# A change to a kernel

A Trainium2 kernel in raw Bass. Each change is traced through the code before it is run; then its result is given, and at the end why.

## The inputs

From the reference program:

~~~python
kernel_name = 'mk_perceiver_d1_seqx_r4_5a2f39'
~~~

The reference program's inputs, by name, type and shape:

~~~text
x: float32 [2, 256, 512]
ctx_2048: float32 [2, 4096, 512]
itok_BxS_0_1023: int32 [2, 256]
L0_xattn_W_kvc: float32 [512, 128]
L0_xattn_W_dq: float32 [512, 192]
L0_xattn_W_uq: float32 [192, 2048]
L0_xattn_W_qr: float32 [192, 1024]
L0_xattn_W_uk: float32 [128, 2048]
L0_xattn_W_kr: float32 [128, 64]
L0_xattn_W_uv: float32 [128, 2048]
L0_xattn_W_o: float32 [2048, 512]
L0_attn_Wq: float32 [512, 1024]
L0_attn_Wk: float32 [512, 512]
L0_attn_Wv: float32 [512, 512]
L0_attn_Wo: float32 [1024, 512]
L0_ffn_w_gate: float32 [1408, 512]
L0_ffn_w_up: float32 [1408, 512]
L0_ffn_w_down: float32 [512, 1408]
L0_ffn_up_reorder_index: int32 [512]
L0_ffn_down_reorder_index: int32 [1408]
~~~

## The kernel

This version passes the check below. Parts that the changes do not touch are left out, as marked.

~~~python
from contextlib import ExitStack
import numpy as np
import concourse.bass as bass
from concourse import mybir
F32 = mybir.dt.float32
BF16 = mybir.dt.bfloat16
I32 = mybir.dt.int32
U32 = mybir.dt.uint32
ALU = mybir.AluOpType
ACT = mybir.ActivationFunctionType
AX = mybir.AxisListType
P = 128
B, S, D = 2, 256, 512
LK = 4096
NT = B * S // P
TPB = S // P
DC = D // P
H, HD, KVC, QC, R = 16, 128, 128, 192, 64
QLO, QHI = P, QC - P
LOOKBACK = 8
WIN = LOOKBACK + 1
GQ = P // H
NG = P // GQ
GK = WIN * GQ
GN = 96
XSCALE = 1.0 / float(np.sqrt(np.float32(HD + R)))
NEG = -1e30
NH, NKV, AD = 16, 8, 64
REP = NH // NKV
SOFTCAP = 50.0
ASCALE = 256.0 ** -0.5
VW = 96
FI = 1408
NB = FI // P
FCH = [(0, 3), (3, 3), (6, 3), (9, 2)]
NCH = len(FCH)
FW = 3 * P
NPC = NB + D // P
FP8_MAX = 448.0
EPS = 1e-5
HG = 4
QUANT = [[(0, 1), (1, 1), (2, 1)], [(3, 1), (4, 1), (5, 2)], [(7, 1), (8, 1), (9, 2)], [(11, 1), (12, 1), (13, 3)]]
class Slot:
    def __init__(self, t, free, done, read):
        self.t, self.free, self.done, self.read = t, free, done, read
class Banks:
    def __init__(self, tensors, done, read):
        self.tensors, self.done, self.read = tensors, done, read
        self.n, self.n_done, self.n_read = 0, [0] * len(tensors), [0] * len(tensors)
        self.slots = {}
    def take(self, key):
        assert key not in self.slots, key
        i = self.n % len(self.tensors)
        self.n += 1
        free = (self.read[i], self.n_read[i])
        self.n_done[i] += 1
        self.n_read[i] += 1
        s = Slot(self.tensors[i], free, (self.done[i], self.n_done[i]), (self.read[i], self.n_read[i]))
        self.slots[key] = s
        return s
class Own:
    def __init__(self, sem):
        self.sem, self.n = sem, 0
    def inc(self, ins):
        self.n += 1
        ins.then_inc(self.sem, 1)
def on_act(kind, i):
    return i % 2 == 0
def chunk(i):
    return FCH[i][0] * P, FCH[i][1] * P
class Arena:
    def __init__(self, nc, at):
        self.nc, self.at = nc, at
    def put(self, name, shape, dt=F32):
        size = int(np.prod(shape[1:])) * (2 if dt == BF16 else 4)
        t = self.nc.alloc_sbuf_tensor_at(name, shape, dt, offset=self.at)
        self.at += (size + 31) // 32 * 32
        return t
def build(nc, a, out):
    with ExitStack() as es:
        T, A, V, G, SP = nc.tensor, nc.scalar, nc.vector, nc.gpsimd, nc.sync
        def sem(name):
            return es.enter_context(nc.semaphore(name))
        banks = Banks([es.enter_context(nc.psum_tensor(f"ps{i}", [P, 512], F32)) for i in range(7)],
                      [sem(f"s_ps_done{i}") for i in range(7)], [sem(f"s_ps_read{i}") for i in range(7)])
        obank = Banks([es.enter_context(nc.psum_tensor("psO", [P, 512], F32))], [sem("s_po_done")], [sem("s_po_read")])
        at, ot_at = banks.slots, obank.slots
        m = Arena(nc, (nc.sbuf_base + 31) // 32 * 32)
        ident, identb = m.put("ident", [P, P]), m.put("identb", [P, P], BF16)
# ... lines 90 to 93 left out
        seg, beg, upos, bstart = (m.put(n, [P, NT]) for n in ("seg", "beg", "upos", "bstart"))
        idxc, idxr, di = m.put("idxc", [P, NT], I32), m.put("idxr", [P, NT], I32), m.put("di", [P, NB], I32)
        wsc = m.put("wsc", [P, 2 * NB + D // P])
        wst = [m.put(f"wst{i}", [P, 6]) for i in range(2)]
        at_rows = m.at
        cg, rt = m.put("cg", [P, WIN * D]), m.put("rt", [P, WIN * 2 * R])
        at_quant = m.at
        wr = [m.put(f"wr{i}", [P, FI]) for i in range(2)]
        wm, wb = m.put("wm", [P, FI], BF16), m.put("wb", [P, FI], BF16)
        at_fold = m.at
        g_lo, g_hi = m.put("g_lo", [P, H * KVC]), m.put("g_hi", [P, H * KVC])
        at_vo = m.at
# ... lines 106 to 113 left out
        kc, kr = m.put("kc", [P, NG * GK + GN - GK]), m.put("kr", [P, NG * GK + GN - GK])
        rtT, kn = m.put("rtT", [P, WIN * P]), m.put("kn", [P, NG * KVC])
# ... lines 116 to 118 left out
        qa, qr, qn, oc = (m.put(n, [P, P * H]) for n in ("qa", "qr", "qn", "oc"))
# ... lines 120 to 143 left out
        qT, kT = m.put("qT", [P, NH * S]), m.put("kT", [P, NKV * S])
# ... lines 145 to 151 left out
        TU = 2
# ... lines 153 to 162 left out
        qrows = nc.dram_tensor("q_rows", (FI, 2 * D), BF16).ap()
        qdown = nc.dram_tensor("q_down", (D, FI), BF16).ap()
        scales = nc.dram_tensor("q_scales", (2 * NB + D // P, P), F32).ap()
        ld = {n: sem("s_ld_" + n) for n in (
            "ident", "segi", "bstart", "pat", "wdq", "x1", "tab", "wkvc", "wkr", "wqr", "wq", "wk", "wv", "wao", "tri", "cg", "rt", "di",
            "qwg", "qwu", "qwd", "wsg", "wsu", "wsd")}
        ld_w = [{n: sem(f"s_ld_{n}{s}") for n in ("uq_lo", "uq_hi", "uk", "uv", "wo")} for s in range(2)]
        ld_wr, ld_wd = [sem(f"s_ld_wr{i}") for i in range(2)], [sem(f"s_ld_wd{i}") for i in range(2)]
        put_wb, put_sc = sem("s_put_wb"), sem("s_put_sc")
        stored = [sem(f"s_stored{u}") for u in range(TU)]
        s_half, s_var, s_rstd, s_hN = sem("s_half"), sem("s_var"), sem("s_rstd"), sem("s_hN")
        s_idx, s_eg, s_zero, s_msk, s_qn = sem("s_idx"), sem("s_eg"), sem("s_zero"), sem("s_msk"), sem("s_qn")
        s_rot, s_exp, s_rec, s_prob, s_qcz = sem("s_rot"), sem("s_exp"), sem("s_rec"), sem("s_prob"), sem("s_qcz")
        s_identb, s_v1, s_srot, s_sn = sem("s_identb"), sem("s_v1"), sem("s_srot"), sem("s_sn")
        s_px, s_tri = sem("s_px"), sem("s_tri")
        s_wtop, s_wmag, s_wout, s_wsc = sem("s_wtop"), sem("s_wmag"), sem("s_wout"), sem("s_wsc")
        s_xtop, s_xscaled, s_xmagic, s_xadded, s_xq = (
            sem(n) for n in ("s_xtop", "s_xscaled", "s_xmagic", "s_xadded", "s_xq"))
        s_gws, s_silu, s_ttop, s_tscaled, s_tmagic, s_tadded, s_tq, s_ot, s_x1 = (
            sem(n) for n in ("s_gws", "s_silu", "s_ttop", "s_tscaled", "s_tmagic", "s_tadded", "s_tq", "s_ot", "s_x1"))
        dve, act = Own(sem("s_dve_own")), Own(sem("s_act_own"))
        def take(key, ring=banks):
            ps = ring.take(key)
            if ps.free[1]:
                T.wait_ge(*ps.free)
            return ps
        def by_hq(buf, h0, n):
            return buf[:].rearrange("p (q h) -> p h q", h=H)[:, h0:h0 + n, :]
        def matmuls(parts):
            for o, terms in parts:
                for n, (l, rh) in enumerate(terms):
                    ins = T.matmul(o, l, rh, start=n == 0, stop=n == len(terms) - 1)
            return ins
        def pe_head_transposes(h):
            s, e, r = h // HG % 2, h % HG * HD, h // HG // 2 + 1
            ps = take(("tr", h))
            for k, o, n in (("uq_lo", 0, P), ("uq_hi", P, QHI), ("uk", QC, P), ("uv", QC + P, P)):
                if h % HG == 0:
                    T.wait_ge(ld_w[s][k], 16 * r)
                ins = T.transpose(ps.t[:, o:o + n], wset[s][k][:, e:e + HD], ident[0:n, 0:n])
            ins.then_inc(ps.done[0], 1)
        def pe_head_fold(h):
            s, e, r = h // HG % 2, h % HG * D, h // HG // 2 + 1
            t = tw[h % 2]
            pg = take(("g", h))
            T.wait_ge(*at["tr", h].read)
            matmuls([(pg.t[:, 0:P], [(t[:, 0:P], t[:, QC:QC + P])]),
                     (pg.t[0:QHI, P:2 * P], [(t[:, P:QC], t[:, QC:QC + P])])]).then_inc(pg.done[0], 1)
            pv = take(("vo", h))
            if h % HG == 0:
                T.wait_ge(ld_w[s]["wo"], 16 * r)
            matmuls([(pv.t[:], [(t[:, QC + P:QC + 2 * P], wset[s]["wo"][:, e:e + D])])]).then_inc(pv.done[0], 1)
        def pe_h_transpose(key, no):
            ps = take(key)
            T.wait_ge(s_hN, no + 1)
            for k in range(DC):
                ins = T.transpose(ps.t[:, k * P:(k + 1) * P], hN[:, k * P:(k + 1) * P], ident[:])
            ins.then_inc(ps.done[0], 1)
        def pe_window_transposes(ti, s):
            for jj in range(3):
                ps = take(("wt", ti, 3 * s + jj))
                for k in range(DC):
                    o = (3 * s + jj) * D + k * P
                    ins = T.transpose(ps.t[:, k * P:(k + 1) * P], cg[:, o:o + P], ident[:])
                ins.then_inc(ps.done[0], 1)
        def pe_key_latents(ti, s):
            ps = take(("kl", ti, s))
            for jj in range(3):
                T.wait_ge(*at["wt", ti, 3 * s + jj].read)
            cb = ct[(3 * ti + s) % 2]
            matmuls([(ps.t[:, 0:3 * P], [(wkvc[:, k * KVC:(k + 1) * KVC], cb[:, k * 3 * P:(k + 1) * 3 * P])
                                         for k in range(DC)])]).then_inc(ps.done[0], 1)
        def pe_output_projection(ti):
            po = take(("xo", ti), obank)
            for n in range(4):
                T.wait_ge(*at["oc", ti, n].read)
            ov = oc[:].rearrange("p (q h) -> p h q", h=H)
            matmuls([(po.t[:], [(ov[:, h, :], vo[:, h * D:(h + 1) * D]) for h in range(H)])]).then_inc(po.done[0], 1)
        def pe_cross(ti):
# ... lines 242 to 279 left out
            for s in range(3):
                ps = take(("kr", ti, s))
                T.wait_ge(*at["kl", ti, s].read)
                matmuls([(ps.t[:, 0:3 * P], [(wkr[:], kc[:, s * 3 * P:(s + 1) * 3 * P])])]).then_inc(ps.done[0], 1)
            for n in range(4):
                ps = take(("qT", ti, n))
                T.wait_ge(s_qn, 2 * ti + n // 2 + 1)
                for i in range(4):
                    ins = T.transpose(ps.t[:, i * P:(i + 1) * P], qn[:, (4 * n + i) * P:(4 * n + i + 1) * P], ident[:])
                ins.then_inc(ps.done[0], 1)
            for n in range(4):
                T.wait_ge(*at["qa", ti, n].read)
                T.wait_ge(*at["qT", ti, n].read)
            for s in range(3):
                T.wait_ge(*at["kr", ti, s].read)
            T.wait_ge(s_msk, ti + 1)
            if ti == 0:
                T.wait_ge(s_eg, 1)
                T.wait_ge(s_zero, 1)
            for n in range(4):
                ps = take(("sc", ti, n))
                matmuls([(ps.t[:, i * GN:(i + 1) * GN],
                          [(eg[:, g * P:(g + 1) * P], msk[:]),
                           (qa[:, g * P:(g + 1) * P], kc[:, g * GK:g * GK + GN]),
                           (qr[:, g * P:(g + 1) * P], kr[:, g * GK:g * GK + GN])])
                         for i, g in enumerate(range(4 * n, 4 * n + 4))]).then_inc(ps.done[0], 1)
                ps = take(("kn", ti, n))
                for i in range(4):
                    g = 4 * n + i
                    ins = T.transpose(ps.t[0:GK, i * P:(i + 1) * P], kc[:, g * GK:(g + 1) * GK], ident[:])
                ins.then_inc(ps.done[0], 1)
            if ti:
                pe_output_projection(ti - 1)
            for n in range(4):
                T.wait_ge(*at["kn", ti, n].read)
            pe_weights_transposed(ti, 0)
            for n in range(4):
# ... lines 317 to 323 left out
        def pe_weights_transposed(ti, n):
            ps = take(("pT", ti, n))
            T.wait_ge(s_prob, 4 * ti + n + 1)
            for i in range(4):
                ins = T.transpose(ps.t[0:GK, i * P:(i + 1) * P], pr[n][:, i * GK:(i + 1) * GK], ident[:])
            ins.then_inc(ps.done[0], 1)
# ... lines 330 to 357 left out
        def pe_att_scores(b, kh):
            q3 = qT[:, kh * REP * S:(kh + 1) * REP * S].rearrange("p (r q) -> p r q", r=REP)
            p0 = take(("s0", b, kh))
            matmuls([(p0.t[:], [(kT[:, kh * S:kh * S + P], qT[:, kh * REP * S:(kh + 1) * REP * S])])]).then_inc(p0.done[0], 1)
            p1 = take(("s1", b, kh))
            matmuls([(p1.t[:, 0:REP * P], [(kT[:, kh * S + P:(kh + 1) * S], q3[:, :, P:S])])]).then_inc(p1.done[0], 1)
        def pe_att_values(b, kh):
            y = take(("y", b, kh))
            T.wait_ge(s_tri, NKV * b + kh + 1)
            x = px[kh % 3]
            va, vb = v1[:, kh * VW:(kh + 1) * VW], v1[:, (NKV + kh) * VW:(NKV + kh + 1) * VW]
            parts = [(y.t[:, r * VW:(r + 1) * VW], [(x[:, r * S:r * S + P], va)]) for r in range(REP)]
            parts += [(y.t[:, (REP + r) * VW:(REP + r + 1) * VW],
                       [(x[:, r * S + P:(r + 1) * S], va), (x[:, REP * S + r * P:REP * S + (r + 1) * P], vb)])
                      for r in range(REP)]
            matmuls(parts).then_inc(y.done[0], 1)
# ... lines 374 to 445 left out
        def tensor_program():
# ... lines 447 to 459 left out
            for step in range(NT // TU):
                pe_ffn(step)
        def copy_out(dst, ps, src):
            A.wait_ge(*ps.done)
            A.activation(dst, src, ACT.Copy).then_inc(ps.read[0], 1)
        def act_cross(ti):
            for m in range(9):
# ... lines 467 to 471 left out
                    ps = at["wt", ti, m]
                    copy_out(cb[:].rearrange("p (k j q) -> p k j q", k=DC, j=3)[:, :, m % 3, :], ps,
                             ps.t[:].rearrange("p (k q) -> p k q", k=DC))
            copy_out(hT[:], at["hT", ti], at["hT", ti].t[:])
            for s in range(3):
                if on_act("rt", s):
                    ps = at["rt", ti, s]
# ... lines 479 to 483 left out
            A.wait_ge(*pq.done)
            A.activation(qc[:, 0:P], pq.t[:, 0:P], ACT.Copy)
            A.activation(qc[0:QHI, P:2 * P], pq.t[0:QHI, P:2 * P], ACT.Copy).then_inc(pq.read[0], 1)
            act_quant(*QUANT[ti][0])
            for key, dst in (("qa", qa), ("qT", qr)):
                for n in range(4):
                    if on_act(key, n):
                        ps = at[key, ti, n]
                        copy_out(by_hq(dst, 4 * n, 4), ps, ps.t[:].rearrange("p (h q) -> p h q", h=4))
            act_quant(*QUANT[ti][1])
            for n in range(4):
                A.wait_ge(*at["sc", ti, n].read)
                A.activation(pr[n][:], pr[n][:], ACT.Exp, scale=XSCALE).then_inc(s_exp, 1)
                if on_act("kn", n):
                    ps = at["kn", ti, n]
                    if ti == 0 and n == 0:
                        A.wait_ge(s_zero, 1)
                    copy_out(kn[0:GK, n * 512:(n + 1) * 512], ps, ps.t[0:GK, :])
            act_quant(*QUANT[ti][2])
            for n in range(4):
                ps = at["pT", ti, n]
                if n >= 2:
                    A.wait_ge(*at["oc", ti, n - 2].done)
                copy_out(pt[n % 2][0:GK, :], ps, ps.t[0:GK, :])
        def act_quant(first, count):
            for p in range(first, min(first + count, NPC)):
                segs, e = (2, 2 * D) if p < NB else (1, FI)
                w, s, n = wr[p % 2], wst[p % 2], e // segs
                A.wait_ge(s_wtop, p + 1)
                if p:
                    A.wait_ge(s_wout, p)
                for k in range(segs):
                    act.inc(A.activation(w[:, k * n:(k + 1) * n], w[:, k * n:(k + 1) * n], ACT.Copy, scale=s[:, 4 + k:5 + k]))
                A.wait_ge(act.sem, act.n)
                A.activation(wm[:, 0:e], w[:, 0:e], ACT.Abs, scale=2.0 ** 20).then_inc(s_wmag, 1)
        def act_project(b, t):
            ps = at["sv", b * TPB + t]
            if b:
                A.wait_ge(*at["y", b - 1, NKV - 1].done)
            copy_out(v1[:, t * (NKV * VW):(t + 1) * (NKV * VW)].rearrange("p (h w) -> p h w", w=VW)[:, :, 0:AD], ps,
                     ps.t[:].rearrange("p (h d) -> p h d", h=NKV))
        def act_project_transposes(b, t):
            i = b * TPB + t
            if b:
                A.wait_ge(*at["s1", b - 1, NKV - 1].done)
            for key, dst, quads in (("skT", kT, 2), ("sqT", qT, 4)):
                for n in range(quads):
                    if on_act(key, n):
                        ps = at[key, i, n]
                        copy_out(dst[:].rearrange("p (h s) -> p h s", s=S)[:, 4 * n:4 * n + 4, t * P:(t + 1) * P], ps,
                                 ps.t[:].rearrange("p (h q) -> p h q", h=4))
# ... lines 535 to 613 left out
        def copy_in(dst, ps, src):
            V.wait_ge(*ps.done)
            V.tensor_copy(dst, src).then_inc(ps.read[0], 1)
        def dve_layer_norm(no, xin, st, hN):
            if no == 0:
                V.wait_ge(ld["x1"], 16)
            dve.inc(V.bn_stats(st[:, 0:6], xin))
            V.wait_ge(dve.sem, dve.n)
            dve.inc(V.bn_aggr(st[:, 6:8], st[:, 0:6]))
            V.wait_ge(dve.sem, dve.n)
            V.tensor_scalar(st[:, 8:9], st[:, 7:8], EPS, None, ALU.add).then_inc(s_var, 1)
            V.wait_ge(s_rstd, no + 1)
            V.tensor_scalar(hN[:], xin, st[:, 6:7], st[:, 9:10], ALU.subtract, ALU.mult).then_inc(s_hN, 1)
# ... lines 627 to 637 left out
        def dve_output_projection(ti):
            xin, po = x1[:, ti * D:(ti + 1) * D], ot_at["xo", ti]
            V.wait_ge(*po.done)
            V.tensor_tensor(xin, po.t[:], xin, ALU.add).then_inc(po.read[0], 1)
# ... lines 642 to 655 left out
        def dve_cross(ti):
            for s in range(4):
# ... lines 658 to 671 left out
                if s:
                    ps = at["kl", ti, s - 1]
                    if ti:
                        V.wait_ge(*at["kn", ti - 1, 3].done)
                    copy_in(kc[:, 0:NG * GK].rearrange("p (g j q) -> p j g q", g=NG, j=WIN)[:, 3 * s - 3:3 * s], ps,
                            ps.t[:, 0:3 * P].rearrange("p (j g q) -> p j g q", j=3, g=NG))
            dve_quant(*QUANT[ti][0])
            if ti == 0:
                V.wait_ge(ld["pat"], 16)
            else:
# ... lines 682 to 688 left out
            if ti == 0:
                V.wait_ge(s_zero, 1)
            V.tensor_tensor(msk[:, 0:GK], mtmp[:, GK:], pat[:, 0:GK], ALU.add).then_inc(s_msk, 1)
            for s in range(3):
# ... lines 693 to 703 left out
                if not on_act("qa", n):
                    ps = at["qa", ti, n]
                    copy_in(by_hq(qa, 4 * n, 4), ps, ps.t[:].rearrange("p (h q) -> p h q", h=4))
            dve_quant(*QUANT[ti][1])
            for s in range(3):
                ps = at["kr", ti, s]
                V.wait_ge(*at["rt", ti, s].read)
# ... lines 711 to 714 left out
                if not on_act("qT", n):
                    ps = at["qT", ti, n]
                    copy_in(by_hq(qr, 4 * n, 4), ps, ps.t[:].rearrange("p (h q) -> p h q", h=4))
            for n in range(4):
                p, s, ps = pr[n], sm[n], at["sc", ti, n]
                sv = ps.t[:, 0:4 * GN].rearrange("p (g k) -> p g k", g=4)[:, :, 0:GK]
                pv = p[:].rearrange("p (g k) -> p g k", g=4)
# ... lines 722 to 724 left out
                dve.inc(V.tensor_reduce(s[:, 0:4], sv, AX.X, ALU.max))
                V.wait_ge(dve.sem, dve.n)
                V.tensor_tensor(pv, sv, s[:, 0:4].unsqueeze(2).to_broadcast([P, 4, GK]), ALU.subtract).then_inc(ps.read[0], 1)
                V.wait_ge(s_exp, 4 * ti + n + 1)
                dve.inc(V.tensor_reduce(s[:, 4:8], pv, AX.X, ALU.add))
                V.wait_ge(dve.sem, dve.n)
                V.reciprocal(s[:, 8:12], s[:, 4:8]).then_inc(s_rec, 1)
                if not on_act("kn", n):
                    ps = at["kn", ti, n]
                    copy_in(kn[0:GK, n * 512:(n + 1) * 512], ps, ps.t[0:GK, :])
            dve_quant(*QUANT[ti][2])
            if ti:
                dve_output_projection(ti - 1)
            for n in range(4):
# ... lines 739 to 741 left out
                copy_in(oc[:, n * 512:(n + 1) * 512], ps, ps.t[:])
        def dve_piece_top(p):
            o, segs = (2 * p, 2) if p < NB else (p + NB, 1)
            w, s = wr[p % 2], wst[p % 2]
            if p < NB:
                V.wait_ge(ld_wr[p % 2], 16 * (p // 2 + 1))
            else:
                V.wait_ge(ld_wd[p % 2], 16 * ((p - NB) // 2 + 1))
            sv = (w[:, 0:2 * D] if segs == 2 else w[:]).rearrange("p (s n) -> p s n", s=segs)
            if p >= 2:
                V.wait_ge(s_wmag, p - 1)
            dve.inc(V.tensor_reduce(s[:, 0:segs], sv, AX.X, ALU.max, apply_absolute_value=True))
            V.wait_ge(dve.sem, dve.n)
            dve.inc(V.reciprocal(s[:, 2:2 + segs], s[:, 0:segs]))
            V.tensor_scalar(wsc[:, o:o + segs], s[:, 0:segs], -1.0 / FP8_MAX, None, ALU.mult).then_inc(s_wsc, 1)
            V.wait_ge(dve.sem, dve.n)
            V.tensor_scalar(s[:, 4:4 + segs], s[:, 2:2 + segs], FP8_MAX, None, ALU.mult).then_inc(s_wtop, 1)
        def dve_piece_out(p):
            e = 2 * D if p < NB else FI
            w = wr[p % 2]
            V.wait_ge(s_wmag, p + 1)
            dve.inc(V.scalar_tensor_tensor(w[:, 0:e], wm[:, 0:e], 1.5 * 2.0 ** 14, w[:, 0:e], ALU.max, ALU.add))
            V.wait_ge(dve.sem, dve.n)
            if p:
                V.wait_ge(put_wb, 16 * p)
            V.scalar_tensor_tensor(wb[:, 0:e], wm[:, 0:e], 1.5 * 2.0 ** 14, w[:, 0:e], ALU.max, ALU.subtract).then_inc(s_wout, 1)
        def dve_quant(first, count):
            for k in range(first, first + count):
                if k:
                    dve_piece_out(k - 1)
                if k < NPC:
                    dve_piece_top(k)
        def dve_magic(y, m, signal):
            dve.inc(V.tensor_scalar(m.bitcast(U32), y.bitcast(U32), 0x7F800000, 0x00400000, ALU.bitwise_and, ALU.bitwise_or))
            V.wait_ge(dve.sem, dve.n)
            V.tensor_scalar(m, m, 1.5 * 2.0 ** -6, 2.0 ** 20, ALU.max, ALU.mult).then_inc(signal, 1)
        def dve_project(b, t):
            i = b * TPB + t
# ... lines 780 to 797 left out
        def dve_project_transposes(b, t):
            i = b * TPB + t
            if b:
                V.wait_ge(*at["s1", b - 1, NKV - 1].done)
            for key, dst, quads in (("skT", kT, 2), ("sqT", qT, 4)):
                for n in range(quads):
                    if not on_act(key, n):
                        ps = at[key, i, n]
                        copy_in(dst[:].rearrange("p (h s) -> p h s", s=S)[:, 4 * n:4 * n + 4, t * P:(t + 1) * P], ps,
                                ps.t[:].rearrange("p (h q) -> p h q", h=4))
# ... lines 808 to 854 left out
        def dve_gate(step, u, i):
            ti, w, n = step * TU + u, ft[u], chunk(i)[1]
            g, t = w["g"][i], w["t"][i]
            V.wait_ge(s_silu, TU * (NCH * step + i) + u + 1)
            V.wait_ge(*at["pu", ti, i].read)
            dve.inc(V.tensor_tensor(t[:, 0:n], t[:, 0:n], g[:, 0:n], ALU.mult))
            V.wait_ge(dve.sem, dve.n)
            dve.inc(V.tensor_reduce(w["tops"][:, i:i + 1], t[:, 0:n], AX.X, ALU.max, apply_absolute_value=True))
        def dve_finish(ti):
            w, po, xin = ft[ti % TU], ot_at["pd", ti], x1[:, ti * D:(ti + 1) * D]
            if ti >= TU:
                V.wait_ge(stored[ti % TU], 16 * (ti // TU))
            if ti == 0:
                V.wait_ge(ld["wsd"], 16)
            V.wait_ge(*po.done)
            V.scalar_tensor_tensor(w["ot"][:], po.t[:], w["ts"][:, 2:3], wsd[:], ALU.mult, ALU.mult).then_inc(po.read[0], 1)
            V.wait_ge(*po.read)
            V.tensor_tensor(w["ot"][:], w["ot"][:], xin, ALU.add).then_inc(s_ot, 1)
# ... lines 873 to 941 left out
        def pool_rstd(no, st):
            G.wait_ge(s_var, no + 1)
            G.tensor_tensor(st[:, 9:10], st[:, 8:9], half[:], ALU.pow).then_inc(s_rstd, 1)
        def pool_gather(ti):
            if ti == 0:
                G.wait_ge(s_idx, 2)
            else:
                G.wait_ge(*at["wt", ti - 1, 8].done)
            G.indirect_dma_start(cg[:], None, a["ctx"].rearrange("b s d -> (b s) d"),
                                 bass.IndirectOffsetOnAxis(ap=idxc[:, ti:ti + 1], axis=0)).then_inc(ld["cg"], 16)
            if ti:
                G.wait_ge(*at["rt", ti - 1, 2].done)
            G.indirect_dma_start(rt[:], None, a["ktab"],
                                 bass.IndirectOffsetOnAxis(ap=idxr[:, ti:ti + 1], axis=0)).then_inc(ld["rt"], 16)
        def pool_rope(ps, dst, ra_, rb_, first, rot, made):
            av = ra_[:].rearrange("p (h d) -> p h d", h=8)
            bv = rb_[:].rearrange("p (h d) -> p h d", h=8)
            G.wait_ge(rot, 2 * first)
            G.wait_ge(*ps.read)
            G.tensor_tensor(dst.rearrange("p (h c d) -> p h c d", h=8, c=2), av.unsqueeze(2).to_broadcast([P, 8, 2, AD]),
                            bv.unsqueeze(2).to_broadcast([P, 8, 2, AD]), ALU.add).then_inc(made, 1)
        def pool_cross(ti):
            pool_rstd(ti, st)
            if ti + 1 < NT:
                pool_gather(ti + 1)
            pool_quant(*QUANT[ti][0])
            for n in range(2):
                if ti:
                    G.wait_ge(*at["qT", ti - 1, 3].done)
                pool_rope(at["qr", ti, n], qn[:, n * 1024:(n + 1) * 1024], ra, rb, 2 * ti + n + 1, s_rot, s_qn)
            pool_quant(*QUANT[ti][1])
            for n in range(4):
                pv = pr[n][:].rearrange("p (g k) -> p g k", g=4)
                G.wait_ge(s_rec, 4 * ti + n + 1)
                G.tensor_tensor(pv, pv, sm[n][:, 8:12].unsqueeze(2).to_broadcast([P, 4, GK]), ALU.mult).then_inc(s_prob, 1)
            pool_quant(*QUANT[ti][2])
        def pool_rows(p):
            if p >= NB:
                return
            if p >= 2:
                G.wait_ge(s_wout, p - 1)
            else:
                G.wait_ge(ld["di"], 16)
            G.indirect_dma_start(wr[p % 2][:, 0:2 * D], None, a["w_gu"],
                                 bass.IndirectOffsetOnAxis(ap=di[:, p:p + 1], axis=0)).then_inc(ld_wr[p % 2], 16)
        def pool_quant(first, count):
            for k in range(first, first + count):
                if k:
                    pool_rows(k + 1)
        def pool_project(b, t):
            i = b * TPB + t
            for n in range(2):
                if i:
                    G.wait_ge(*at["sqT", i - 1, 3].done)
                pool_rope(at["sq", i, n], sn[:, n * 1024:(n + 1) * 1024], sa, sbb, 2 * i + n + 1, s_srot, s_sn)
        def pool_att_mask(b, kh):
            x = px[kh % 3]
            d0 = x[:, 0:REP * S].rearrange("p (r q) -> p r q", r=REP)[:, :, 0:P]
            d1 = x[:, REP * S:].rearrange("p (r q) -> p r q", r=REP)
            G.wait_ge(s_px, NKV * b + kh + 1)
            if b == 0 and kh == 0:
                G.wait_ge(ld["tri"], 16)
            G.tensor_tensor(d0, d0, tri[:].unsqueeze(1).to_broadcast([P, REP, P]), ALU.mult)
            G.tensor_tensor(d1, d1, tri[:].unsqueeze(1).to_broadcast([P, REP, P]), ALU.mult).then_inc(s_tri, 1)
        def pool_self(b):
            pool_rstd(NT + b * TPB, st)
            pool_project(b, 0)
            pool_rstd(NT + b * TPB + 1, st)
            pool_project(b, 1)
            pool_att_mask(b, 0)
            for kh in range(NKV):
                if kh + 1 < NKV:
                    pool_att_mask(b, kh + 1)
        def pool_ffn(step):
            tis = [step * TU + u for u in range(TU)]
            for u, ti in enumerate(tis):
                pool_rstd(2 * NT + ti, ft[u]["st"])
            for u, ti in enumerate(tis):
                w = ft[u]
                G.wait_ge(s_xmagic, ti + 1)
                G.tensor_tensor(w["hN"][:], w["hN"][:], w["xm"][:], ALU.add).then_inc(s_xadded, 1)
            if step == 0:
                G.wait_ge(ld["wsg"], 16)
            for i in range(NCH):
                o, n = chunk(i)
                for u, ti in enumerate(tis):
                    g = ft[u]["g"][i]
                    G.wait_ge(*at["pg", ti, i].read)
                    G.tensor_tensor(g[:, 0:n], g[:, 0:n], wsg[:, o:o + n], ALU.mult).then_inc(s_gws, 1)
            for u, ti in enumerate(tis):
                for i in range(NCH):
                    t, g, n = ft[u]["t"][i], ft[u]["g"][i], chunk(i)[1]
                    G.wait_ge(s_tmagic, NCH * ti + i + 1)
                    G.tensor_tensor(t[:, 0:n], t[:, 0:n], g[:, 0:n], ALU.add).then_inc(s_tadded, 1)
        def gpsimd_program():
# ... lines 1037 to 1039 left out
            G.memset(wqr_hi[:], 0.0)
            G.memset(msk[:], 0.0).then_inc(s_zero, 1)
            G.wait_ge(*at["vo", H - 1].read)
            G.memset(kn[:], 0.0)
            for t in pt:
                G.memset(t[:], 0.0)
            for t in (kc, kr):
                ins = G.memset(t[:, NG * GK:], 0.0)
            ins.then_inc(s_zero, 1)
            pool_rows(0)
            pool_rows(1)
            for ti in range(NT):
                pool_cross(ti)
            G.wait_ge(*ot_at["xo", NT - 1].read)
            v1v = v1[:].rearrange("p (x w) -> p x w", w=VW)
# ... lines 1055 to 1059 left out
            for step in range(NT // TU):
                pool_ffn(step)
        def sp_down(p):
            SP.wait_ge(s_wout, p - 1)
            r = (p - NB) * P
            SP.dma_start(wr[p % 2][:], a["w_down"][r:r + P, :]).then_inc(ld_wd[p % 2], 16)
        def sp_piece(p):
            SP.wait_ge(s_wout, p + 1)
            if p < NB:
                SP.dma_start(qrows[p * P:(p + 1) * P, :], wb[:, 0:2 * D]).then_inc(put_wb, 16)
            else:
                SP.dma_start(qdown[(p - NB) * P:(p - NB + 1) * P, :], wb[:]).then_inc(put_wb, 16)
            if NB <= p + 2 < NPC:
                sp_down(p + 2)
        def sync_program():
            SP.dma_start(ident[:], a["eye"]).then_inc(ld["ident"], 16)
            SP.dma_start(segi[:], a["itok"].rearrange("b (t p) -> p (b t)", p=P)).then_inc(ld["segi"], 16)
            SP.dma_start(bstart[:], a["bstart"]).then_inc(ld["bstart"], 16)
            SP.dma_start(di[:], a["d_idx"].rearrange("(c p) -> p c", p=P)).then_inc(ld["di"], 16)
            for g in range(H // HG):
                s, col = g % 2, g * HG * HD
                for k, src in (("uq_lo", a["W_uq"][0:QLO, col:col + HG * HD]), ("uq_hi", a["W_uq"][QLO:QC, col:col + HG * HD]),
                               ("uk", a["W_uk"][:, col:col + HG * HD]), ("uv", a["W_uv"][:, col:col + HG * HD]),
                               ("wo", a["W_o"][col:col + HG * HD, :].rearrange("(h p) d -> p h d", p=HD))):
                    if g >= 2:
                        SP.wait_ge(*at["vo" if k == "wo" else "tr", HG * (g - 2) + HG - 1].done)
                    w = wset[s][k]
                    SP.dma_start(w[:].rearrange("p (h d) -> p h d", h=HG) if k == "wo" else w[:], src).then_inc(ld_w[s][k], 16)
            SP.dma_start(pat[:], a["pat"]).then_inc(ld["pat"], 16)
            SP.dma_start(wdq[:].rearrange("p (k n) -> p k n", k=DC), a["W_dq"].rearrange("(k p) n -> p k n", p=P)).then_inc(ld["wdq"], 16)
            SP.dma_start(x1[:].rearrange("p (t d) -> p t d", t=NT), a["x"].rearrange("b (t p) d -> p (b t) d", p=P)).then_inc(ld["x1"], 16)
            SP.dma_start(tab[:].rearrange("p (t d) -> p t d", t=NT), a["qtab"].rearrange("(t p) d -> p t d", p=P)).then_inc(ld["tab"], 16)
            SP.dma_start(wkvc[:].rearrange("p (k n) -> p k n", k=DC), a["W_kvc"].rearrange("(k p) n -> p k n", p=P)).then_inc(ld["wkvc"], 16)
            SP.dma_start(wkr[:, 0:R], a["W_kr"]).then_inc(ld["wkr"], 16)
            SP.dma_start(wkr[:, R:R + R // 2], a["W_kr"][:, R // 2:R]).then_inc(ld["wkr"], 16)
            SP.dma_start(wkr[:, R + R // 2:2 * R], a["W_kr"][:, 0:R // 2]).then_inc(ld["wkr"], 16)
            SP.dma_start(wqr_lo[:], a["W_qr"][0:QLO, :]).then_inc(ld["wqr"], 16)
            SP.wait_ge(s_zero, 1)
            SP.dma_start(wqr_hi[0:QHI, :], a["W_qr"][QLO:QC, :]).then_inc(ld["wqr"], 16)
            for p in range(12):
                sp_piece(p)
            SP.wait_ge(*at["wt", NT - 1, 8].done)
            SP.dma_start(wk[:].rearrange("p (k n) -> p k n", k=DC), a["Wk"].rearrange("(k p) n -> p k n", p=P)).then_inc(ld["wk"], 16)
            SP.wait_ge(*at["rt", NT - 1, 2].done)
            SP.dma_start(wv[:].rearrange("p (k n) -> p k n", k=DC), a["Wv"].rearrange("(k p) n -> p k n", p=P)).then_inc(ld["wv"], 16)
            sp_piece(12)
            SP.wait_ge(*at["qa", NT - 1, 3].done)
            SP.dma_start(wao[:].rearrange("p (k n) -> p k n", k=8), a["Wo"].rearrange("(k p) n -> p k n", p=P)).then_inc(ld["wao"], 16)
            sp_piece(13)
            sp_piece(14)
            SP.wait_ge(put_wb, 16 * NPC)
            SP.dma_start(wq[:].rearrange("p (k n) -> p k n", k=DC), a["Wq"].rearrange("(k p) n -> p k n", p=P)).then_inc(ld["wq"], 16)
            SP.wait_ge(s_wsc, NPC)
            SP.dma_start(scales.rearrange("c p -> p c"), wsc[:]).then_inc(put_sc, 16)
            SP.wait_ge(*ot_at["xo", NT - 1].read)
            SP.dma_start(tri[:], a["tri"]).then_inc(ld["tri"], 16)
            for k in range(DC):
                SP.dma_start_transpose(qwg[:, k * FI:(k + 1) * FI], qrows[:, k * P:(k + 1) * P]).then_inc(ld["qwg"], 16)
            for k in range(DC):
                SP.dma_start_transpose(qwu[:, k * FI:(k + 1) * FI], qrows[:, D + k * P:D + (k + 1) * P]).then_inc(ld["qwu"], 16)
            for k in range(NB):
                SP.dma_start_transpose(qwd[:, k * D:(k + 1) * D], qdown[:, k * P:(k + 1) * P]).then_inc(ld["qwd"], 16)
            SP.wait_ge(put_sc, 16)
            sv = scales[0:2 * NB, :].rearrange("(c g) p -> g c p", g=2)
            SP.dma_start(wsg[:].rearrange("p (c q) -> p c q", c=NB), sv[0:1].to_broadcast([P, NB, P])).then_inc(ld["wsg"], 16)
            SP.dma_start(wsu[:].rearrange("p (c q) -> p c q", c=NB), sv[1:2].to_broadcast([P, NB, P])).then_inc(ld["wsu"], 16)
            SP.dma_start(wsd[:], scales[2 * NB:, :].rearrange("c p -> (c p)").unsqueeze(0).to_broadcast([P, D])).then_inc(ld["wsd"], 16)
            for ti in range(NT):
                SP.wait_ge(s_ot, ti + 1)
                SP.dma_start(out.rearrange("b s d -> (b s) d")[ti * P:(ti + 1) * P, :], ft[ti % TU]["ot"][:]).then_inc(stored[ti % TU], 16)
            for u in range(TU):
                SP.wait_ge(stored[u], 16 * (NT // TU))
# ... lines 1132 to 1146 left out
    place = np.broadcast_to(np.arange(GK) // GQ, (P, GK))
# ... lines 1148 to 1156 left out
NAMES = {
# ... lines 1158 to 1164 left out
def kernel(**inputs):
# ... lines 1166 to 1171 left out
    a = {k[3:]: nc.dram_tensor(k, v.shape, mybir.dt.from_np(v.dtype), kind="ExternalInput").ap()
         for k, v in arrays.items()}
    out = nc.dram_tensor("out_0", (B, S, D), F32, kind="ExternalOutput").ap()
# ... lines 1175 to 1178 left out
~~~

## The check

Each version is built for the chip and then run in the instruction-level simulator with its race detector on. The run must end, and the outputs must be finite and agree with the reference within bounds. A version can fail by a data race, a semaphore race, a deadlock, NaN or inf, wrong values, a read of memory that it has not written, or a refusal by the build. The simulator fills memory that was never written with NaN and refuses most reads of bytes that still belong to an earlier tile.

## Change 1, to the kernel above

~~~diff
--- before.py
+++ after.py
@@ -39,7 +39,7 @@
 FP8_MAX = 448.0
 EPS = 1e-5
 HG = 4
-QUANT = [[(0, 1), (1, 1), (2, 1)], [(3, 1), (4, 1), (5, 2)], [(7, 1), (8, 1), (9, 2)], [(11, 1), (12, 1), (13, 3)]]
+QSTEPS = [[1, 1, 1, 1, 1, 1, 0, 0, 0, 0, 0]] + [[1, 1, 1, 0, 1, 1, 1, 1, 1, 0, 5]] * 2 + [[1, 1, 1, 0, 1, 1, 1, 1, 1, 0, 6]]
 class Slot:
     def __init__(self, t, free, done, read):
         self.t, self.free, self.done, self.read = t, free, done, read
@@ -66,6 +66,11 @@
         ins.then_inc(self.sem, 1)
 def on_act(kind, i):
     return i % 2 == 0
+def qsteps(ti, place):
+    first = sum(map(sum, QSTEPS[:ti])) + sum(QSTEPS[ti][:place])
+    return range(first, first + QSTEPS[ti][place])
+def qtops(ti, place):
+    return [(j + 2) // 3 for j in qsteps(ti, place) if (j == 0 or j % 3 == 1) and (j + 2) // 3 < NPC]
 def chunk(i):
     return FCH[i][0] * P, FCH[i][1] * P
 class Arena:
@@ -94,12 +99,12 @@
         seg, beg, upos, bstart = (m.put(n, [P, NT]) for n in ("seg", "beg", "upos", "bstart"))
         idxc, idxr, di = m.put("idxc", [P, NT], I32), m.put("idxr", [P, NT], I32), m.put("di", [P, NB], I32)
         wsc = m.put("wsc", [P, 2 * NB + D // P])
-        wst = [m.put(f"wst{i}", [P, 6]) for i in range(2)]
+        wst = [m.put(f"wst{i}", [P, 6]) for i in range(3)]
         at_rows = m.at
         cg, rt = m.put("cg", [P, WIN * D]), m.put("rt", [P, WIN * 2 * R])
         at_quant = m.at
-        wr = [m.put(f"wr{i}", [P, FI]) for i in range(2)]
-        wm, wb = m.put("wm", [P, FI], BF16), m.put("wb", [P, FI], BF16)
+        wr = [m.put(f"wr{i}", [P, FI]) for i in range(3)]
+        wm = [m.put(f"wm{i}", [P, FI], BF16) for i in range(2)]
         at_fold = m.at
         g_lo, g_hi = m.put("g_lo", [P, H * KVC]), m.put("g_hi", [P, H * KVC])
         at_vo = m.at
@@ -167,15 +172,15 @@
             "ident", "segi", "bstart", "pat", "wdq", "x1", "tab", "wkvc", "wkr", "wqr", "wq", "wk", "wv", "wao", "tri", "cg", "rt", "di",
             "qwg", "qwu", "qwd", "wsg", "wsu", "wsd")}
         ld_w = [{n: sem(f"s_ld_{n}{s}") for n in ("uq_lo", "uq_hi", "uk", "uv", "wo")} for s in range(2)]
-        ld_wr, ld_wd = [sem(f"s_ld_wr{i}") for i in range(2)], [sem(f"s_ld_wd{i}") for i in range(2)]
-        put_wb, put_sc = sem("s_put_wb"), sem("s_put_sc")
+        ld_wr, ld_wd = [sem(f"s_ld_wr{i}") for i in range(3)], [sem(f"s_ld_wd{i}") for i in range(3)]
+        put_wb, put_sc = [sem(f"s_put_wb{i}") for i in range(2)], sem("s_put_sc")
         stored = [sem(f"s_stored{u}") for u in range(TU)]
         s_half, s_var, s_rstd, s_hN = sem("s_half"), sem("s_var"), sem("s_rstd"), sem("s_hN")
         s_idx, s_eg, s_zero, s_msk, s_qn = sem("s_idx"), sem("s_eg"), sem("s_zero"), sem("s_msk"), sem("s_qn")
         s_rot, s_exp, s_rec, s_prob, s_qcz = sem("s_rot"), sem("s_exp"), sem("s_rec"), sem("s_prob"), sem("s_qcz")
         s_identb, s_v1, s_srot, s_sn = sem("s_identb"), sem("s_v1"), sem("s_srot"), sem("s_sn")
         s_px, s_tri = sem("s_px"), sem("s_tri")
-        s_wtop, s_wmag, s_wout, s_wsc = sem("s_wtop"), sem("s_wmag"), sem("s_wout"), sem("s_wsc")
+        s_wtop, s_wmag, s_wadd, s_wout, s_wsc = (sem(n) for n in ("s_wtop", "s_wmag", "s_wadd", "s_wout", "s_wsc"))
         s_xtop, s_xscaled, s_xmagic, s_xadded, s_xq = (
             sem(n) for n in ("s_xtop", "s_xscaled", "s_xmagic", "s_xadded", "s_xq"))
         s_gws, s_silu, s_ttop, s_tscaled, s_tmagic, s_tadded, s_tq, s_ot, s_x1 = (
@@ -288,6 +293,12 @@
                     ins = T.transpose(ps.t[:, i * P:(i + 1) * P], qn[:, (4 * n + i) * P:(4 * n + i + 1) * P], ident[:])
                 ins.then_inc(ps.done[0], 1)
             for n in range(4):
+                ps = take(("kn", ti, n))
+                for i in range(4):
+                    g = 4 * n + i
+                    ins = T.transpose(ps.t[0:GK, i * P:(i + 1) * P], kc[:, g * GK:(g + 1) * GK], ident[:])
+                ins.then_inc(ps.done[0], 1)
+            for n in range(4):
                 T.wait_ge(*at["qa", ti, n].read)
                 T.wait_ge(*at["qT", ti, n].read)
             for s in range(3):
@@ -303,11 +314,6 @@
                            (qa[:, g * P:(g + 1) * P], kc[:, g * GK:g * GK + GN]),
                            (qr[:, g * P:(g + 1) * P], kr[:, g * GK:g * GK + GN])])
                          for i, g in enumerate(range(4 * n, 4 * n + 4))]).then_inc(ps.done[0], 1)
-                ps = take(("kn", ti, n))
-                for i in range(4):
-                    g = 4 * n + i
-                    ins = T.transpose(ps.t[0:GK, i * P:(i + 1) * P], kc[:, g * GK:(g + 1) * GK], ident[:])
-                ins.then_inc(ps.done[0], 1)
             if ti:
                 pe_output_projection(ti - 1)
             for n in range(4):
@@ -472,6 +478,8 @@
                     ps = at["wt", ti, m]
                     copy_out(cb[:].rearrange("p (k j q) -> p k j q", k=DC, j=3)[:, :, m % 3, :], ps,
                              ps.t[:].rearrange("p (k q) -> p k q", k=DC))
+                if m % 3 == 2 and m > 2:
+                    act_quant(qtops(ti, m // 3 - 1))
             copy_out(hT[:], at["hT", ti], at["hT", ti].t[:])
             for s in range(3):
                 if on_act("rt", s):
@@ -484,38 +492,42 @@
             A.wait_ge(*pq.done)
             A.activation(qc[:, 0:P], pq.t[:, 0:P], ACT.Copy)
             A.activation(qc[0:QHI, P:2 * P], pq.t[0:QHI, P:2 * P], ACT.Copy).then_inc(pq.read[0], 1)
-            act_quant(*QUANT[ti][0])
-            for key, dst in (("qa", qa), ("qT", qr)):
-                for n in range(4):
-                    if on_act(key, n):
-                        ps = at[key, ti, n]
-                        copy_out(by_hq(dst, 4 * n, 4), ps, ps.t[:].rearrange("p (h q) -> p h q", h=4))
-            act_quant(*QUANT[ti][1])
+            act_quant(qtops(ti, 2) + qtops(ti, 3))
+            for n in (0, 2):
+                ps = at["qa", ti, n]
+                copy_out(by_hq(qa, 4 * n, 4), ps, ps.t[:].rearrange("p (h q) -> p h q", h=4))
+            act_quant(qtops(ti, 4))
+            for n in (0, 2):
+                ps = at["qT", ti, n]
+                copy_out(by_hq(qr, 4 * n, 4), ps, ps.t[:].rearrange("p (h q) -> p h q", h=4))
+            if ti == 0:
+                A.wait_ge(s_zero, 1)
+            for n in (0, 2):
+                ps = at["kn", ti, n]
+                copy_out(kn[0:GK, n * 512:(n + 1) * 512], ps, ps.t[0:GK, :])
+            act_quant(qtops(ti, 5))
             for n in range(4):
                 A.wait_ge(*at["sc", ti, n].read)
                 A.activation(pr[n][:], pr[n][:], ACT.Exp, scale=XSCALE).then_inc(s_exp, 1)
-                if on_act("kn", n):
-                    ps = at["kn", ti, n]
-                    if ti == 0 and n == 0:
-                        A.wait_ge(s_zero, 1)
-                    copy_out(kn[0:GK, n * 512:(n + 1) * 512], ps, ps.t[0:GK, :])
-            act_quant(*QUANT[ti][2])
+                if n:
+                    act_quant(qtops(ti, 5 + n))
+            act_quant(qtops(ti, 9) + qtops(ti, 10))
             for n in range(4):
                 ps = at["pT", ti, n]
                 if n >= 2:
                     A.wait_ge(*at["oc", ti, n - 2].done)
                 copy_out(pt[n % 2][0:GK, :], ps, ps.t[0:GK, :])
-        def act_quant(first, count):
-            for p in range(first, min(first + count, NPC)):
+        def act_quant(pieces):
+            for p in pieces:
                 segs, e = (2, 2 * D) if p < NB else (1, FI)
-                w, s, n = wr[p % 2], wst[p % 2], e // segs
+                w, s, n = wr[p % 3], wst[p % 3], e // segs
                 A.wait_ge(s_wtop, p + 1)
-                if p:
-                    A.wait_ge(s_wout, p)
                 for k in range(segs):
                     act.inc(A.activation(w[:, k * n:(k + 1) * n], w[:, k * n:(k + 1) * n], ACT.Copy, scale=s[:, 4 + k:5 + k]))
+                if p >= 2:
+                    A.wait_ge(put_wb[p % 2], 16 * (p // 2))
                 A.wait_ge(act.sem, act.n)
-                A.activation(wm[:, 0:e], w[:, 0:e], ACT.Abs, scale=2.0 ** 20).then_inc(s_wmag, 1)
+                A.activation(wm[p % 2][:, 0:e], w[:, 0:e], ACT.Abs, scale=2.0 ** 20).then_inc(s_wmag, 1)
         def act_project(b, t):
             ps = at["sv", b * TPB + t]
             if b:
@@ -675,7 +687,7 @@
                         V.wait_ge(*at["kn", ti - 1, 3].done)
                     copy_in(kc[:, 0:NG * GK].rearrange("p (g j q) -> p j g q", g=NG, j=WIN)[:, 3 * s - 3:3 * s], ps,
                             ps.t[:, 0:3 * P].rearrange("p (j g q) -> p j g q", j=3, g=NG))
-            dve_quant(*QUANT[ti][0])
+                dve_quant(ti, s)
             if ti == 0:
                 V.wait_ge(ld["pat"], 16)
             else:
@@ -704,7 +716,7 @@
                 if not on_act("qa", n):
                     ps = at["qa", ti, n]
                     copy_in(by_hq(qa, 4 * n, 4), ps, ps.t[:].rearrange("p (h q) -> p h q", h=4))
-            dve_quant(*QUANT[ti][1])
+                    dve_quant(ti, 4 + n // 2)
             for s in range(3):
                 ps = at["kr", ti, s]
                 V.wait_ge(*at["rt", ti, s].read)
@@ -715,6 +727,9 @@
                 if not on_act("qT", n):
                     ps = at["qT", ti, n]
                     copy_in(by_hq(qr, 4 * n, 4), ps, ps.t[:].rearrange("p (h q) -> p h q", h=4))
+            for n in (1, 3):
+                ps = at["kn", ti, n]
+                copy_in(kn[0:GK, n * 512:(n + 1) * 512], ps, ps.t[0:GK, :])
             for n in range(4):
                 p, s, ps = pr[n], sm[n], at["sc", ti, n]
                 sv = ps.t[:, 0:4 * GN].rearrange("p (g k) -> p g k", g=4)[:, :, 0:GK]
@@ -725,14 +740,12 @@
                 dve.inc(V.tensor_reduce(s[:, 0:4], sv, AX.X, ALU.max))
                 V.wait_ge(dve.sem, dve.n)
                 V.tensor_tensor(pv, sv, s[:, 0:4].unsqueeze(2).to_broadcast([P, 4, GK]), ALU.subtract).then_inc(ps.read[0], 1)
+                dve_quant(ti, 6 + n)
                 V.wait_ge(s_exp, 4 * ti + n + 1)
                 dve.inc(V.tensor_reduce(s[:, 4:8], pv, AX.X, ALU.add))
                 V.wait_ge(dve.sem, dve.n)
                 V.reciprocal(s[:, 8:12], s[:, 4:8]).then_inc(s_rec, 1)
-                if not on_act("kn", n):
-                    ps = at["kn", ti, n]
-                    copy_in(kn[0:GK, n * 512:(n + 1) * 512], ps, ps.t[0:GK, :])
-            dve_quant(*QUANT[ti][2])
+            dve_quant(ti, 10)
             if ti:
                 dve_output_projection(ti - 1)
             for n in range(4):
@@ -742,35 +755,40 @@
                 copy_in(oc[:, n * 512:(n + 1) * 512], ps, ps.t[:])
         def dve_piece_top(p):
             o, segs = (2 * p, 2) if p < NB else (p + NB, 1)
-            w, s = wr[p % 2], wst[p % 2]
+            w, s = wr[p % 3], wst[p % 3]
             if p < NB:
-                V.wait_ge(ld_wr[p % 2], 16 * (p // 2 + 1))
+                V.wait_ge(ld_wr[p % 3], 16 * (p // 3 + 1))
             else:
-                V.wait_ge(ld_wd[p % 2], 16 * ((p - NB) // 2 + 1))
+                V.wait_ge(ld_wd[p % 3], 16 * ((p - NB) // 3 + 1))
             sv = (w[:, 0:2 * D] if segs == 2 else w[:]).rearrange("p (s n) -> p s n", s=segs)
-            if p >= 2:
-                V.wait_ge(s_wmag, p - 1)
+            if p >= 3:
+                V.wait_ge(s_wmag, p - 2)
             dve.inc(V.tensor_reduce(s[:, 0:segs], sv, AX.X, ALU.max, apply_absolute_value=True))
             V.wait_ge(dve.sem, dve.n)
             dve.inc(V.reciprocal(s[:, 2:2 + segs], s[:, 0:segs]))
             V.tensor_scalar(wsc[:, o:o + segs], s[:, 0:segs], -1.0 / FP8_MAX, None, ALU.mult).then_inc(s_wsc, 1)
             V.wait_ge(dve.sem, dve.n)
             V.tensor_scalar(s[:, 4:4 + segs], s[:, 2:2 + segs], FP8_MAX, None, ALU.mult).then_inc(s_wtop, 1)
+        def dve_piece_round(p):
+            e = 2 * D if p < NB else FI
+            w, x = wr[p % 3][:, 0:e], wm[p % 2][:, 0:e]
+            V.wait_ge(s_wmag, p + 1)
+            V.scalar_tensor_tensor(w, x, 1.5 * 2.0 ** 14, w, ALU.max, ALU.add).then_inc(s_wadd, 1)
         def dve_piece_out(p):
             e = 2 * D if p < NB else FI
-            w = wr[p % 2]
-            V.wait_ge(s_wmag, p + 1)
-            dve.inc(V.scalar_tensor_tensor(w[:, 0:e], wm[:, 0:e], 1.5 * 2.0 ** 14, w[:, 0:e], ALU.max, ALU.add))
-            V.wait_ge(dve.sem, dve.n)
-            if p:
-                V.wait_ge(put_wb, 16 * p)
-            V.scalar_tensor_tensor(wb[:, 0:e], wm[:, 0:e], 1.5 * 2.0 ** 14, w[:, 0:e], ALU.max, ALU.subtract).then_inc(s_wout, 1)
-        def dve_quant(first, count):
-            for k in range(first, first + count):
-                if k:
-                    dve_piece_out(k - 1)
-                if k < NPC:
-                    dve_piece_top(k)
+            w, x = wr[p % 3][:, 0:e], wm[p % 2][:, 0:e]
+            V.wait_ge(s_wadd, p + 1)
+            V.scalar_tensor_tensor(x, x, 1.5 * 2.0 ** 14, w, ALU.max, ALU.subtract).then_inc(s_wout, 1)
+        def dve_quant(ti, place):
+            for j in qsteps(ti, place):
+                if j == 0:
+                    dve_piece_top(0)
+                elif j % 3 == 1 and (j + 2) // 3 < NPC:
+                    dve_piece_top((j + 2) // 3)
+                elif j % 3 == 2:
+                    dve_piece_round((j - 1) // 3)
+                elif j % 3 == 0:
+                    dve_piece_out((j - 1) // 3)
         def dve_magic(y, m, signal):
             dve.inc(V.tensor_scalar(m.bitcast(U32), y.bitcast(U32), 0x7F800000, 0x00400000, ALU.bitwise_and, ALU.bitwise_or))
             V.wait_ge(dve.sem, dve.n)
@@ -964,30 +982,31 @@
             pool_rstd(ti, st)
             if ti + 1 < NT:
                 pool_gather(ti + 1)
-            pool_quant(*QUANT[ti][0])
+            for place in range(4):
+                pool_quant(ti, place)
             for n in range(2):
                 if ti:
                     G.wait_ge(*at["qT", ti - 1, 3].done)
                 pool_rope(at["qr", ti, n], qn[:, n * 1024:(n + 1) * 1024], ra, rb, 2 * ti + n + 1, s_rot, s_qn)
-            pool_quant(*QUANT[ti][1])
+            pool_quant(ti, 4)
+            pool_quant(ti, 5)
             for n in range(4):
                 pv = pr[n][:].rearrange("p (g k) -> p g k", g=4)
                 G.wait_ge(s_rec, 4 * ti + n + 1)
                 G.tensor_tensor(pv, pv, sm[n][:, 8:12].unsqueeze(2).to_broadcast([P, 4, GK]), ALU.mult).then_inc(s_prob, 1)
-            pool_quant(*QUANT[ti][2])
+            for place in range(6, 11):
+                pool_quant(ti, place)
         def pool_rows(p):
-            if p >= NB:
-                return
-            if p >= 2:
-                G.wait_ge(s_wout, p - 1)
+            if p >= 3:
+                G.wait_ge(s_wout, p - 2)
             else:
                 G.wait_ge(ld["di"], 16)
-            G.indirect_dma_start(wr[p % 2][:, 0:2 * D], None, a["w_gu"],
-                                 bass.IndirectOffsetOnAxis(ap=di[:, p:p + 1], axis=0)).then_inc(ld_wr[p % 2], 16)
-        def pool_quant(first, count):
-            for k in range(first, first + count):
-                if k:
-                    pool_rows(k + 1)
+            G.indirect_dma_start(wr[p % 3][:, 0:2 * D], None, a["w_gu"],
+                                 bass.IndirectOffsetOnAxis(ap=di[:, p:p + 1], axis=0)).then_inc(ld_wr[p % 3], 16)
+        def pool_quant(ti, place):
+            for j in qsteps(ti, place):
+                if j and j % 3 == 0 and j // 3 + 2 < NB:
+                    pool_rows(j // 3 + 2)
         def pool_project(b, t):
             i = b * TPB + t
             for n in range(2):
@@ -1048,6 +1067,7 @@
             ins.then_inc(s_zero, 1)
             pool_rows(0)
             pool_rows(1)
+            pool_rows(2)
             for ti in range(NT):
                 pool_cross(ti)
             G.wait_ge(*ot_at["xo", NT - 1].read)
@@ -1060,17 +1080,17 @@
             for step in range(NT // TU):
                 pool_ffn(step)
         def sp_down(p):
-            SP.wait_ge(s_wout, p - 1)
+            SP.wait_ge(s_wout, p - 2)
             r = (p - NB) * P
-            SP.dma_start(wr[p % 2][:], a["w_down"][r:r + P, :]).then_inc(ld_wd[p % 2], 16)
+            SP.dma_start(wr[p % 3][:], a["w_down"][r:r + P, :]).then_inc(ld_wd[p % 3], 16)
         def sp_piece(p):
             SP.wait_ge(s_wout, p + 1)
             if p < NB:
-                SP.dma_start(qrows[p * P:(p + 1) * P, :], wb[:, 0:2 * D]).then_inc(put_wb, 16)
+                SP.dma_start(qrows[p * P:(p + 1) * P, :], wm[p % 2][:, 0:2 * D]).then_inc(put_wb[p % 2], 16)
             else:
-                SP.dma_start(qdown[(p - NB) * P:(p - NB + 1) * P, :], wb[:]).then_inc(put_wb, 16)
-            if NB <= p + 2 < NPC:
-                sp_down(p + 2)
+                SP.dma_start(qdown[(p - NB) * P:(p - NB + 1) * P, :], wm[p % 2][:]).then_inc(put_wb[p % 2], 16)
+            if NB <= p + 3 < NPC:
+                sp_down(p + 3)
         def sync_program():
             SP.dma_start(ident[:], a["eye"]).then_inc(ld["ident"], 16)
             SP.dma_start(segi[:], a["itok"].rearrange("b (t p) -> p (b t)", p=P)).then_inc(ld["segi"], 16)
@@ -1107,7 +1127,8 @@
             SP.dma_start(wao[:].rearrange("p (k n) -> p k n", k=8), a["Wo"].rearrange("(k p) n -> p k n", p=P)).then_inc(ld["wao"], 16)
             sp_piece(13)
             sp_piece(14)
-            SP.wait_ge(put_wb, 16 * NPC)
+            for i in range(2):
+                SP.wait_ge(put_wb[i], 16 * ((NPC + 1 - i) // 2))
             SP.dma_start(wq[:].rearrange("p (k n) -> p k n", k=DC), a["Wq"].rearrange("(k p) n -> p k n", p=P)).then_inc(ld["wq"], 16)
             SP.wait_ge(s_wsc, NPC)
             SP.dma_start(scales.rearrange("c p -> p c"), wsc[:]).then_inc(put_sc, 16)
~~~

### Trace

1. The diff, hunk by hunk.
- `QUANT` becomes `QSTEPS`, four rows of 11 places.
- `qsteps` and `qtops` are new.
- `wst` and `wr` go from 2 to 3 buffers. `wm` becomes two buffers and `wb` is removed.
- `ld_wr` and `ld_wd` get 3 semaphores each, `put_wb` gets 2, and `s_wadd` is new.
- In `pe_cross` the four `kn` takes move ahead of the four `sc` takes.
- `act_cross`: quant calls are spread out, and `kn` 0 and 2 are copied before the exps. `act_quant` loses its `s_wout` wait and gains one on `put_wb`.
- `dve_cross`: quant at 11 places, and `kn` 1 and 3 copied before the softmax. `dve_piece_out` is split into round and out.
- Pool, `sp_down`, `sp_piece` and the final SP waits use indices mod 3 and parities.

2. Step numbering. The rows sum to 6, 13, 13 and 14, total 46, so j runs 0..45. j=0 is top 0; j=3k+1 is top k+1, j=3k+2 is round k, j=3k+3 is out k. NPC is 15, so out 14 is j=45, and j=43 (top 15) is skipped by both `dve_quant` and `qtops`. Every piece gets each stage once.

3. Are all places called on each engine? DVE: the s loop gives 0..3, `4 + n // 2` with n=1,3 gives 4 and 5, `6 + n` gives 6..9, then 10. ACT: m=5 gives 0, m=8 gives 1, then 2+3, 4, 5, `5 + n` for n=1..3 gives 6, 7, 8, then 9+10. Pool: 0..3, 4, 5, 6..10. All complete, in increasing order. Inside the softmax loop `s` is rebound to a tensor, but the call there uses `n`.

4. The `wr` ring. `pool_rows(p)` waits `s_wout >= p-2`, which means out p-3 has finished with `wr[p%3]`. Rows 0, 1, 2 are preloaded; j=3 gives rows 3, j=24 gives rows 10, and j=27 would give 11 and is refused by `< NB`. `sp_down(11..14)` comes from `sp_piece(8..11)` with the same wait. Load counts: piece 10 waits `ld_wr[1]` at 64 (pieces 1, 4, 7, 10). Pieces 11 and 14 share `ld_wd[2]` at 16 and 32, and 14 is issued only after out 11, so no two loads fill one semaphore together.

5. `wst[p%3]`: top p overwrites it after `s_wmag >= p-2`, so ACT has finished piece p-3. For p=3 that is 1. Ordered.

6. `wm[p%2]` now carries magnitudes, results and the store source. Can ACT's Abs for p overwrite a store still being read? It waits `put_wb[p % 2] >= 16*(p//2)`: p=2 and p=3 need 16, p=13 needs 96 (1,3,5,7,9,11), p=14 needs 112 (0..12 even). Each is exactly the full count through p-2, and that store itself waited on `s_wout`. The next store of the parity needs out p, hence this Abs, so each parity has one store in flight. As the DMA page of the Trainium skill asks, only full counts are taken as landed.

7. Out reads and writes `x` in place while reading `w` from round. `V.wait_ge(s_wadd, p + 1)` covers the same-engine read-after-write, which the VectorE page says the DRAIN does not make safe. The operands are all SBUF, starting at partition 0. Pieces 11 and up use width 1408, filled by load and Abs before the full `wm[...][:]` store.

8. Final waits: `(16 - i) // 2` gives 8 and 7. Even pieces number 8, odd pieces 7. `wq` and the transposes from `qrows`/`qdown` follow both.

9. Deadlock, ti=0. Places hold top0, top1, round0, out0, top2, round1. Round 0 is in DVE's s=2 and needs ACT piece 0 after m=5; the window tiles through 5 are served by ACT and by DVE's earlier trips. ACT piece 2 at place 4 needs store 0, out at place 3. Round 1 needs piece 1, done after m=8. Nothing circular.

10. ti=1, j=6..18: out1, top3, round2, –, out2, top4, round3, out3, top5, –, then round4, out4, top6, round5, out5. Top 5 at place 8 needs rows 5, issued by Pool at place 4, before its probability multiplications. Top 6 needs rows 6 from place 7 on Pool, after all four `s_rec` waits; DVE has given those before place 10. ACT piece 5 follows exp 3, while DVE's top 5 sits in trip n=2 before `s_exp`, so it needs nothing later.

11. ti=2, j=19..31: top 7's rows came at j=15. Top 10 at place 10 needs rows 10 from Pool place 6. Top 11 needs `sp_down(11)`, released by out 8 at j=27. ti=3, j=32..45: top 12 needs out 9 (previous row) and top 14 needs out 11 (place 5). ACT piece 14 needs store 12, which SP issues after `wt` 8 and `rt` 2 of the last tile, both much earlier on PE. Stores 13 and 14 block no later piece. These chains end.

12. PSUM ring of 7 with the new order kr0-2, qT0-3, kn0-3, sc0-3. kn0..2 reuse kr0..2, kn3 reuses qT0, sc0..2 reuse qT1..3, sc3 reuses kn0, pT0 reuses kn1. DVE drains kr, qT1/3, kn1/3 before any sc; ACT drains qT0/2, kn0/2 before the exps. Every freed bank is released ahead of its need, and one `read` increment per take remains.

13. The moved `kn` removes an implied order. DVE overwrites `kc` in the next tile after `at["kn", ti - 1, 3].done`, which formerly followed sc3 and now precedes all score matmuls that read `kc`. Is that a race? The same DVE queue has already consumed `at["sc", ti-1, 3]`: its `tensor_reduce` needs that matmul's result before the subtract, and ACT's exp, awaited by `V.wait_ge(s_exp, 4 * ti + n + 1)`, follows that subtract. The wait on sc `done` is presumably in left-out lines 722-724, outside the diff. So `kc`, and DVE's other score operands `kr` and `msk`, are rewritten later than sc3.

14. The early `kn` transposes read `kc` columns up to 1152, written before kl `read` was met for the kr matmuls. Overwriting `kn` follows a PE transpose that PE issued after the previous tile's value matmuls; the TensorE page says matmuls complete in program order. For ti=0, Pool's `kn` memset precedes the ropes that raise `s_qn`, and PE waits on `s_qn` before qT and so before kn, as for the tail of `kc`.

15. Space: `wr` adds 5632 bytes, `wst` 32, `wm`+`wb` stay at 5632. The total and most of the overlays are left out, so it cannot be formed. The `wq` load needs 16384 bytes, and the old quant region already held 16896. Semaphores rise by four to about 100 printed.

16. Weighing: no fault appears in the printed lines. The riskiest access is DVE's write of `kc` after the weakened `kn` wait, closed by DVE's own passage through sc3 with `V.wait_ge(s_exp, 4 * ti + n + 1)`. The residual risk is the unseen arena layout. The forecast is that the version passes.

Verdict before the run: it passes the check (chance of passing: 84 in 100).

### Result

The version passed the check. It also gave the right result on a Trainium2 chip.

## Why change 1 passed

A near version failed with a semaphore race:

~~~text
SemaphoreRace: SP (I-4950) increments semaphore 156:s_put_wb from 64 to 80 and is not ordered after Activation (I-2811)'s wait for it >= 64, which can be met by SP (I-4948) (incremented it to 64) and also by this update: on hardware the wait may pass after either.
~~~

From that version to this one:

~~~diff
--- before.py
+++ after.py
@@ -174,5 +174,5 @@
         ld_w = [{n: sem(f"s_ld_{n}{s}") for n in ("uq_lo", "uq_hi", "uk", "uv", "wo")} for s in range(2)]
         ld_wr, ld_wd = [sem(f"s_ld_wr{i}") for i in range(3)], [sem(f"s_ld_wd{i}") for i in range(3)]
-        put_wb, put_sc = sem("s_put_wb"), sem("s_put_sc")
+        put_wb, put_sc = [sem(f"s_put_wb{i}") for i in range(2)], sem("s_put_sc")
         stored = [sem(f"s_stored{u}") for u in range(TU)]
         s_half, s_var, s_rstd, s_hN = sem("s_half"), sem("s_var"), sem("s_rstd"), sem("s_hN")
@@ -526,5 +526,5 @@
                     act.inc(A.activation(w[:, k * n:(k + 1) * n], w[:, k * n:(k + 1) * n], ACT.Copy, scale=s[:, 4 + k:5 + k]))
                 if p >= 2:
-                    A.wait_ge(put_wb, 16 * (p - 1))
+                    A.wait_ge(put_wb[p % 2], 16 * (p // 2))
                 A.wait_ge(act.sem, act.n)
                 A.activation(wm[p % 2][:, 0:e], w[:, 0:e], ACT.Abs, scale=2.0 ** 20).then_inc(s_wmag, 1)
@@ -1087,7 +1087,7 @@
             SP.wait_ge(s_wout, p + 1)
             if p < NB:
-                SP.dma_start(qrows[p * P:(p + 1) * P, :], wm[p % 2][:, 0:2 * D]).then_inc(put_wb, 16)
+                SP.dma_start(qrows[p * P:(p + 1) * P, :], wm[p % 2][:, 0:2 * D]).then_inc(put_wb[p % 2], 16)
             else:
-                SP.dma_start(qdown[(p - NB) * P:(p - NB + 1) * P, :], wm[p % 2][:]).then_inc(put_wb, 16)
+                SP.dma_start(qdown[(p - NB) * P:(p - NB + 1) * P, :], wm[p % 2][:]).then_inc(put_wb[p % 2], 16)
             if NB <= p + 3 < NPC:
                 sp_down(p + 3)
@@ -1128,5 +1128,6 @@
             sp_piece(13)
             sp_piece(14)
-            SP.wait_ge(put_wb, 16 * NPC)
+            for i in range(2):
+                SP.wait_ge(put_wb[i], 16 * ((NPC + 1 - i) // 2))
             SP.dma_start(wq[:].rearrange("p (k n) -> p k n", k=DC), a["Wq"].rearrange("(k p) n -> p k n", p=P)).then_inc(ld["wq"], 16)
             SP.wait_ge(s_wsc, NPC)
~~~

The change drops `wb`, so `wm[p % 2]` holds the magnitudes, then the result, and is also the source of the store. ACT's Abs for piece p must not overwrite store p-2 while it is still reading. `A.wait_ge(put_wb[p % 2], 16 * (p // 2))` guards that: p=5 needs 32 on `put_wb[1]`, from stores 1 and 3.

The next increment of that semaphore is store 5. It waits for out 5, which needs `s_wadd`, then `s_wmag`, and so this same Abs. No other increment can meet the wait.

The near version had one `put_wb` and waited for `16 * (p - 1)`. At p=5 that is 64, after stores 0 to 3. Store 4 needs only out 4, and nothing puts it behind ACT's wait for piece 5 or behind the last increment of store 3. The message names that pair: SP's increment from 64 to 80 against ACT's wait for 64. That these are store 4 and piece 5 follows from the counts.

The message shows the rule: a wait must not be meetable by an update that is ordered neither after the wait nor after the increments it counts. The DMA page gives the hardware reason: two DMAs in flight on one semaphore can fill each other's count, so part of store 3 could still be reading `wm[1]`. That corruption was not run. The final waits, 128 and 112, cover 8 even and 7 odd stores.

The trace in hindsight. The forecast was right. Step 6 decided it, with one store in flight per parity and exact full counts.

Step 16 is false where `kc` is "closed by DVE's own passage through sc3 with `V.wait_ge(s_exp, 4 * ti + n + 1)`". That exp waits on DVE's own subtract, so the wait adds no order after the score matmul. The tie is a wait for that bank's `done`, likely in left-out lines, as step 13 said.

Step 14 leaned on unseen value matmuls, and step 15 on an unseen arena layout. The pass settles for this check that the layout builds and that the `kc` and `kn` reuse is ordered. The chip run adds only that the result was right there.

To carry over. When a DMA's source buffer becomes a two-slot ring, check for each reuse wait whether the next store can be issued both before that wait is passed and before the stores it counts have landed. If it can, a semaphore shared by both slots is not enough, and one per slot, waited at its full count, is what held here.
